# Linear recurrence with layer normalisation and top-one routed expert layer

A Trainium2 kernel in raw Bass, and a series of changes to it. Each change is traced through the code, then its result is given.

The first phase walks over groups of 256 tokens: VectorE takes statistics and runs the scan, ScalarE normalises `x_sb` in place, and TensorE transposes and multiplies split high and low float32r parts into PSUM. The sync engine streams `x_sb` and `w_stage` in through small rings and stores x, the recurrent output and the mean and inverse deviation into the DRAM tensor `rows`, while gpsimd adds up expert counts and scatters token ids into `slot_table`. The second phase gathers whole rows by expert into `row_sb`, which overlays the first phase's part of `work`, applies the expert matrix, SiLU, product and residual, and scatters the result to the output. Every engine has its own instruction stream, and explicit semaphores with counts by group or tile order all sharing between them.

## The inputs

The reference program's inputs, by name, type and shape:

~~~text
L0_attn_inputs: float32 [4, 2048, 512]
L0_attn_A: float32 [512]
L0_attn_BC: float32 [512, 512]
L0_ffn_gate_w: float32 [8, 512]
L0_ffn_expert_w: float32 [8, 512, 512]
~~~

## The kernel

This version passes the check below. Parts that the changes do not touch are left out, as marked.

~~~python
from contextlib import ExitStack
import numpy as np
import concourse.bass as bass
from concourse import mybir
ALU = mybir.AluOpType
ACT = mybir.ActivationFunctionType
AX = mybir.AxisListType
F32 = mybir.dt.float32
F32R = mybir.dt.float32r
BF16 = mybir.dt.bfloat16
I32 = mybir.dt.int32
P = 128
EPS = 1e-5
def bass_recurrent_routed(nc, x_in, a_in, bc_in, gate_in, expert_in, out):
    BATCH, SEQ, D = x_in.shape
    E = gate_in.shape[0]
    O = bc_in.shape[1]
    TOKENS = BATCH * SEQ
    CH = D // P
    TPG = 2
    GT = TPG * P
    GROUPS = TOKENS // GT
    GPB = SEQ // GT
    BLOCKS = E * CH
    TILES = TOKENS // P + E - 1
    XR = 4
    WR = 2
    RR = 6
    OR = 3
    LOOPS = TILES // RR - 1
    PAD = 16
    ROW = D + O + PAD
    TROWS = E * TOKENS // P + P
    LATE = 2
    LAST = (GROUPS - 1) % 2
    EMPTY = TOKENS
    assert D == O and BLOCKS == GROUPS and CH == 4 and WR == 2 and GPB % 4 == 0 and GROUPS % 4 == 0
    rows = nc.dram_tensor("token_rows", (TOKENS, ROW), F32).ap()
    table = nc.dram_tensor("slot_table", (TROWS, P), I32).ap()
    table_flat = table.rearrange("r q -> (r q)").unsqueeze(1)
    x_flat = x_in.rearrange("b s d -> (b s) d")
    x_g = x_flat.rearrange("(g t p) d -> g p t d", p=P, t=TPG)
    rows_g = rows.rearrange("(g t p) d -> g p t d", p=P, t=TPG)
    out_flat = out.rearrange("b s d -> (b s) d")
    w_e = expert_in.rearrange("e (f p) c -> e f p c", p=P)
    with ExitStack() as ctx:
        def sb(name, shape, dt):
            return ctx.enter_context(nc.sbuf_tensor(name, shape, dt))
        def sem(name):
            return ctx.enter_context(nc.semaphore(name))
        w_hi = sb("w_hi", [P, BLOCKS, D], F32R)
        w_lo = sb("w_lo", [P, BLOCKS, D], F32R)
        bc_hi = sb("bc_hi", [P, CH, O], F32R)
        bc_lo = sb("bc_lo", [P, CH, O], F32R)
        gate_hl = sb("gate_hl", [P, CH, 2 * E], F32R)
        a_col = sb("a_col", [P, CH], F32)
        split = sb("split", [P, 2, 2, CH * GT], F32R)
        xnt_split = sb("xnt_split", [P, 2, CH * GT], F32R)
        SIZES = {"x": XR * TPG * D, "hs": 2 * CH * GT, "s": 2 * TPG * (O + PAD), "w": WR * D}
        work = sb("work", [P, sum(SIZES.values())], F32)
        at = dict(zip(SIZES, np.cumsum([0, *SIZES.values()]).tolist()))
        def part(start, *shape):
            flat = work[:, start:start + int(np.prod(shape))]
            names = "abcd"[:len(shape)]
            if len(shape) == 1:
                return flat
            return flat.rearrange(f"p ({' '.join(names)}) -> p {' '.join(names)}", **dict(zip(names, shape)))
        x_sb = part(at["x"], XR, TPG, D)
        hs = part(at["hs"], 2, CH, GT)
        s_out = part(at["s"], 2, TPG, O + PAD)
        w_stage = part(at["w"], WR, D)
        hs_hi = [split[:, v, 0, :].rearrange("p (c n) -> p c n", c=CH) for v in range(2)]
        hs_lo = [split[:, v, 1, :].rearrange("p (c n) -> p c n", c=CH) for v in range(2)]
        xnt_hi, xnt_lo = [xnt_split[:, i, :].rearrange("p (c n) -> p c n", c=CH) for i in range(2)]
        gate_raw = work[0:E, at["hs"] + CH * GT:at["hs"] + CH * GT + D]
        bc_raw = part(at["s"], CH, O)
        empty_ids = part(at["x"] + (XR - 1) * TPG * D, TROWS).bitcast(I32)
        row_sb = part(0, RR, ROW)
        xn2 = part(RR * ROW, 2, D)
        o_sb = part(RR * ROW + 2 * D, OR, O)
        plan_at = RR * ROW + 2 * D + OR * O
        slot_tok = part(plan_at, TILES).bitcast(I32)
        assert plan_at >= at["w"] and plan_at + TILES <= sum(SIZES.values())
# ... lines 84 to 101 left out
        id_step = sb("id_step", [P, TPG], I32)
        stats = sb("stats", [P, 2, 6], F32)
        mv = sb("mv", [P, 4, TPG, 2], F32)
        std2 = sb("std2", [P, TPG], F32)
        half = sb("half", [P, TPG], F32)
        std = sb("std", [P, TPG], F32)
        shift = sb("shift", [P, 2, TPG], F32)
        eps_col = sb("eps_col", [P, 1], F32)
        top = sb("top", [P, TPG], F32)
        ranked = sb("ranked", [P, TPG, E], F32)
        first = sb("first", [P, TPG], F32)
        onehot = sb("onehot", [P, 2, TPG, E], BF16)
        placed = sb("placed", [P, TPG, E], F32)
        slot_id = sb("slot_id", [P, 4, TPG], I32)
        seen = sb("seen", [P, 2, TPG, E], BF16)
        tile_i = sb("tile_i", [P, 2, E], I32)
        tile_f = sb("tile_f", [P, E], F32)
        tile_cum = sb("tile_cum", [P, E], F32)
        done = sb("done", [P, E], F32)
        done_n = sb("done_n", [P, E], F32)
        j_col = sb("j_col", [P, 1], F32)
        pick = sb("pick", [P, 4], F32)
        blk_row = sb("blk_row", [P, 1], I32)
        tok_in = sb("tok_in", [P, RR, 1], I32)
        tok_out = sb("tok_out", [P, OR, 1], I32)
        def bank(name, n=1):
            return ctx.enter_context(nc.psum_tensor(name, [P, n, 512], F32))
        ps_xt = bank("ps_xt", 2)
        ps_s = bank("ps_s", 4)
        ps_gate = bank("ps_gate")
        ps_w = bank("ps_w")
        xt_ps = ps_xt[:, :, :].rearrange("p a b -> p (a b)").rearrange("p (c n) -> p c n", c=CH)
        score_ps = ps_gate[:, 0, 0:TPG * 2 * E].rearrange("p (t e) -> p t e", t=TPG)
        rank_ps = ps_gate[:, 0, 32:32 + TPG * E].rearrange("p (t e) -> p t e", t=TPG)
        gate_ps = ps_gate[:, 0, 64:64 + CH * E].rearrange("p (c e) -> p c e", c=CH)
        count_ps = ps_gate[:, 0, 96:96 + E]
        slot_ps = ps_gate[:, 0, 128:128 + P]
        part_ps = ps_gate[0:2 * E, 0, 256:256 + GT]
        w_ps = ps_w[:, 0, :]
        w_turned = w_ps.rearrange("p (k q) -> p k q", k=CH)
        x2_ps = [ps_xt[:, v, :] for v in range(2)]
        z_ps = [ps_s[:, v, :] for v in range(2)]
        g_ps = [ps_s[:, 2 + v, :] for v in range(2)]
        x_loaded = [sem(f"x_loaded{v}") for v in range(XR)]
        x_first = sem("x_first")
        x_copied = sem("x_copied")
        s_stored = [sem(f"s_stored{v}") for v in range(2)]
        a_loaded = sem("a_loaded")
        bc_loaded = sem("bc_loaded")
        gate_loaded = sem("gate_loaded")
        w_loaded = [sem(f"w_loaded{v}") for v in range(WR)]
        table_empty = sem("table_empty")
        id_stored = [sem(f"id_stored{u}") for u in range(4)]
        blk_loaded = sem("blk_loaded")
        row_loaded = [sem(f"row_loaded{u}") for u in range(RR)]
        out_stored = [sem(f"out_stored{u}") for u in range(OR)]
        const_ready = sem("const_ready")
        pad_ready = sem("pad_ready")
        j_row_ready = sem("j_row_ready")
        empty_ready = sem("empty_ready")
        bc_hi_done = sem("bc_hi_done")
        bc_last_hi = sem("bc_last_hi")
        bc_lo_done = sem("bc_lo_done")
        root_loaded = sem("root_loaded")
        silu_loaded = sem("silu_loaded")
        gate_turned = sem("gate_turned")
        gate_hi_done = sem("gate_hi_done")
        gate_ready = sem("gate_ready")
        stats_done = sem("stats_done")
        dev_step = sem("dev_step")
        var_ready = sem("var_ready")
        std_ready = sem("std_ready")
        shift_ready = sem("shift_ready")
        xn_ready = sem("xn_ready")
        xt_done = sem("xt_done")
        xnt_tail = sem("xnt_tail")
        xnt_head = sem("xnt_head")
        xnt_lo_done = sem("xnt_lo_done")
        scan_done = sem("scan_done")
        hi_done = sem("hi_done")
        lo_done = sem("lo_done")
        s_done = sem("s_done")
        s_taken = sem("s_taken")
        mv_taken = sem("mv_taken")
        mv_free = sem("mv_free")
        part_done = sem("part_done")
        part_copied = sem("part_copied")
        score_done = sem("score_done")
        gate_step = sem("gate_step")
        onehot_ready = sem("onehot_ready")
        seen_ready = sem("seen_ready")
        rank_done = sem("rank_done")
        slot_ready = sem("slot_ready")
        id_ready = sem("id_ready")
        w_ready = sem("w_ready")
        wt_done = sem("wt_done")
        w_hi_done = sem("w_hi_done")
        w_lo_done = sem("w_lo_done")
        count_done = sem("count_done")
        plan_step = sem("plan_step")
        blk_row_ready = sem("blk_row_ready")
        e_row_ready = sem("e_row_ready")
        blk_f_ready = sem("blk_f_ready")
        slot_turned = sem("slot_turned")
        slot_tok_ready = sem("slot_tok_ready")
        tok_in_ready = sem("tok_in_ready")
        tok_out_ready = sem("tok_out_ready")
        xn2_ready = sem("xn2_ready")
        x2_done = sem("x2_done")
        x2_hi_done = sem("x2_hi_done")
        x2_lo_done = sem("x2_lo_done")
        z_done = sem("z_done")
        silu_done = sem("silu_done")
        prod_done = sem("prod_done")
        o_ready = sem("o_ready")
        block = ctx.enter_context(nc.Block())
        def rounds(U, it, c, ring):
            return (U // ring) * it + c // ring
        def wait(engine, semaphore, count):
            if not (isinstance(count, int) and count <= 0):
                engine.wait_ge(semaphore, count)
        def block_of(whole, e, c):
            f = c % CH
            return whole[:, bass.ds(CH * (e + c // CH), CH), f * P:(f + 1) * P]
        @block.sync
        def _(sp):
            def load_x(it, c):
                nc.sync.dma_start(x_sb[:, c % XR], x_g[4 * it + c]).then_inc(x_loaded[c % XR], 16)
            def next_x(it, c):
                sp.wait_ge(xt_done, 4 * it + c + 1)
                load_x(it, c + XR)
            def copy_x(it, c):
                nc.sync.dma_start(rows_g[4 * it + c][:, :, 0:D], x_g[4 * it + c]).then_inc(x_copied, 16)
            def store_s(it, c):
                sp.wait_ge(s_taken, TPG * (4 * it + c + 1))
                sp.wait_ge(mv_taken, 4 * it + c + 1)
                nc.sync.dma_start(rows_g[4 * it + c][:, :, D:D + O + PAD], s_out[:, c % 2]).then_inc(s_stored[c % 2], 16)
            def load_w(it, c):
                wait(sp, wt_done, 4 * it + c - WR + 1)
                nc.sync.dma_start(w_stage[:, c % WR], w_e[it + c // CH, c % CH]).then_inc(w_loaded[c % WR], 16)
            nc.sync.dma_start(x_sb[:, 0, 0], x_g[0][:, 0]).then_inc(x_first, 16)
            nc.sync.dma_start(x_sb[:, 0, 1:], x_g[0][:, 1:]).then_inc(x_loaded[0], 16)
            nc.sync.dma_start(gate_raw, gate_in).then_inc(gate_loaded, 16)
            with nc.allow_non_contiguous_dma(reason="512 decay factors, once"):
                nc.sync.dma_start(a_col[:, :], a_in.rearrange("(c p) -> p c", p=P)).then_inc(a_loaded, 16)
            load_x(0, 1)
            nc.sync.dma_start(bc_raw, bc_in.rearrange("(c p) o -> p c o", p=P)).then_inc(bc_loaded, 16)
            load_x(0, 2)
            for c in range(WR):
                load_w(0, c)
            sp.wait_ge(empty_ready, 1)
            nc.sync.dma_start(table.rearrange("(p r) q -> p (r q)", p=P), empty_ids).then_inc(table_empty, 16)
            sp.wait_ge(table_empty, 16)
            load_x(0, XR - 1)
            sp.wait_ge(pad_ready, 1)
            with sp.Fori(0, GROUPS // 4 - 1) as it:
                for c in range(4):
                    next_x(it, c)
                    copy_x(it, c)
                    load_w(it, c + WR)
                    store_s(it, c)
            for c in range(GROUPS - 4, GROUPS):
                if c + WR < BLOCKS:
                    load_w(0, c + WR)
                    for i in range(2):
                        copy_x(0, 2 * c - (GROUPS - 4) + i)
                if c < GROUPS - 1:
                    store_s(0, c)
            sp.wait_ge(mv_taken, GROUPS)
            for t in range(TPG):
                sp.wait_ge(s_taken, TPG * (GROUPS - 1) + t + 1)
                nc.sync.dma_start(rows_g[GROUPS - 1][:, t, D:D + O + PAD], s_out[:, LAST, t]).then_inc(s_stored[LAST], 16)
        @block.gpsimd
        def _(pool):
            nc.gpsimd.memset(empty_ids, EMPTY).then_inc(empty_ready, 1)
            nc.gpsimd.memset(ident[:, :], 0.0).then_inc(const_ready, 1)
            nc.gpsimd.memset(before[:, :], 1.0).then_inc(const_ready, 1)
            nc.gpsimd.memset(ones[:, :], 1.0).then_inc(const_ready, 1)
            nc.gpsimd.memset(ones_f[:, :], 1.0).then_inc(const_ready, 1)
            nc.gpsimd.memset(id_step[:, :], 4 * GT).then_inc(const_ready, 1)
            nc.gpsimd.memset(eps_col[:, :], 4 * EPS).then_inc(const_ready, 1)
            nc.gpsimd.memset(seen[:, 0], 0.0).then_inc(const_ready, 1)
            nc.gpsimd.iota(prio[:, :, :], [[0, TPG], [-1, E]], base=E, channel_multiplier=0,
                           allow_small_or_imprecise_dtypes=True).then_inc(const_ready, 1)
            nc.gpsimd.iota(e_base[:, :, :], [[0, TPG], [TOKENS // P, E]], base=0, channel_multiplier=0,
                           allow_small_or_imprecise_dtypes=True).then_inc(const_ready, 1)
            nc.gpsimd.iota(j_col[:, :], [[0, 1]], base=0, channel_multiplier=1,
                           allow_small_or_imprecise_dtypes=True).then_inc(const_ready, 1)
            nc.gpsimd.iota(token_id[:, :, :], [[GT, 4], [P, TPG]], base=-4 * GT,
                           channel_multiplier=1).then_inc(const_ready, 1)
            pool.wait_ge(const_ready, 11)
            nc.gpsimd.affine_select(out=ident[:, :], in_=ident[:, :], compare_op=ALU.not_equal, fill=1.0,
                                    base=0, pattern=[[-1, P]], channel_multiplier=1).then_inc(const_ready, 1)
            nc.gpsimd.affine_select(out=before[:, :], in_=before[:, :], compare_op=ALU.is_gt, fill=0.0,
                                    base=0, pattern=[[1, P]], channel_multiplier=-1).then_inc(const_ready, 1)
            pool.wait_ge(const_ready, 13)
            def add_identity(it, c):
                w = w_stage[:, c % WR, (c % CH) * P:(c % CH + 1) * P]
                pool.wait_ge(w_loaded[c % WR], 16 * (rounds(4, it, c, WR) + 1))
                nc.gpsimd.tensor_tensor(w, w, ident[:, :], ALU.add).then_inc(w_ready, 1)
            def count(it, c):
                pool.wait_ge(onehot_ready, 4 * it + c + 1)
                wait(pool, rank_done, 4 * it + c)
                wait(pool, seen_ready, 4 * it + c)
                nc.gpsimd.tensor_tensor(seen[:, (c + 1) % 2], seen[:, c % 2], onehot[:, c % 2],
                                        ALU.add).then_inc(seen_ready, 1)
            def low_part(it, c):
                pool.wait_ge(hi_done, 4 * it + c + 1)
                wait(pool, s_done, TPG * (4 * it + c - 1))
                nc.gpsimd.tensor_tensor(hs_lo[c % 2], hs[:, c % 2], hs_hi[c % 2],
                                        ALU.subtract).then_inc(lo_done, 1)
            def next_ids(it, c):
                u = c % 4
                wait(pool, id_stored[u], 32 * rounds(4, it, c, 4))
                nc.gpsimd.tensor_tensor(token_id[:, u], token_id[:, u], id_step[:, :], ALU.add).then_inc(id_ready, 1)
            def scatter_ids(it, c):
                u = c % 4
                pool.wait_ge(table_empty, 16)
                pool.wait_ge(id_ready, 4 * it + c + 1)
                pool.wait_ge(slot_ready, 4 * it + c + 1)
                for t in range(TPG):
                    nc.gpsimd.indirect_dma_start(
                        out=table_flat, out_offset=bass.IndirectOffsetOnAxis(ap=slot_id[:, u, t:t + 1], axis=0),
                        in_=token_id[:, u, t:t + 1], in_offset=None,
                        bounds_check=E * TOKENS - 1, oob_is_err=False).then_inc(id_stored[u], 16)
            pool.wait_ge(bc_loaded, 16)
            nc.gpsimd.tensor_copy(bc_hi[:, CH - 1], bc_raw[:, CH - 1]).then_inc(bc_last_hi, 1)
            pool.wait_ge(bc_last_hi, 1)
            nc.gpsimd.tensor_tensor(bc_lo[:, CH - 1], bc_raw[:, CH - 1], bc_hi[:, CH - 1],
                                    ALU.subtract).then_inc(bc_lo_done, 1)
            add_identity(0, 0)
            pool.wait_ge(bc_lo_done, 2)
            nc.gpsimd.memset(s_out[:, :, :, O + 2:], 0.0).then_inc(pad_ready, 1)
            low_part(0, 0)
            next_ids(0, 0)
            add_identity(0, 1)
            def group(it, c, left=2):
                count(it, c)
                if left >= 1:
                    low_part(it, c + 1)
                    next_ids(it, c + 1)
                scatter_ids(it, c)
                if left >= 2:
                    add_identity(it, c + 2)
            for c in range(4):
                group(0, c)
            with pool.Fori(1, GROUPS // 4 - 1) as it:
                for c in range(4):
                    group(it, c)
            for c in range(GROUPS - 4, GROUPS):
                group(0, c, left=GROUPS - 1 - c)
            nc.gpsimd.iota(j_row, [[1, TILES]], base=0, channel_multiplier=0,
                           allow_small_or_imprecise_dtypes=True).then_inc(j_row_ready, 1)
            for u in range(4):
                pool.wait_ge(id_stored[u], 32 * (GROUPS // 4))
            pool.wait_ge(blk_row_ready, 1)
            nc.gpsimd.indirect_dma_start(
                out=blk_i, out_offset=None, in_=table,
                in_offset=bass.IndirectOffsetOnAxis(ap=blk_row[:, 0:1], axis=0),
                bounds_check=TROWS - 1, oob_is_err=False).then_inc(blk_loaded, 16)
            def gather(it, c):
                u = c % RR
                n = RR * it + c
                if not isinstance(it, int):
                    pool.to_reg(n - RR + 1)
                pool.wait_ge(x_copied, 16 * GROUPS)
                if isinstance(it, int) and n < RR:
                    pool.wait_ge(slot_tok_ready, 1)
                    tok = slot_tok[:, n:n + 1]
                else:
                    pool.wait_ge(tok_in_ready, n - RR + 1)
                    pool.wait_ge(o_ready, n - RR + 1)
                    tok = tok_in[:, u]
                nc.gpsimd.indirect_dma_start(
                    out=row_sb[:, u], out_offset=None, in_=rows,
                    in_offset=bass.IndirectOffsetOnAxis(ap=tok, axis=0),
                    bounds_check=TOKENS - 1, oob_is_err=False).then_inc(row_loaded[u], 16)
            def scatter(it, c):
                u = c % OR
                n = RR * it + c
                if not isinstance(it, int):
                    pool.to_reg(n + 1)
                pool.wait_ge(slot_tok_ready, 1)
                pool.wait_ge(tok_out_ready, n + 1)
                pool.wait_ge(o_ready, n + 1)
                nc.gpsimd.indirect_dma_start(
                    out=out_flat, out_offset=bass.IndirectOffsetOnAxis(ap=tok_out[:, u], axis=0),
                    in_=o_sb[:, u], in_offset=None,
                    bounds_check=TOKENS - 1, oob_is_err=False).then_inc(out_stored[u], 16)
            for v in range(2):
                pool.wait_ge(s_stored[v], 16 * (GROUPS // 2 + (TPG - 1 if v == LAST else 0)))
            for c in range(RR):
                gather(0, c)
            with pool.Fori(0, LOOPS) as it:
                for c in range(RR):
                    scatter(it, c)
                    gather(it, c + RR)
            for c in range(RR * LOOPS, TILES):
                scatter(0, c)
                if c + RR < TILES:
                    gather(0, c + RR)
            for u in range(OR):
                pool.wait_ge(out_stored[u], 16 * len(range(u, TILES, OR)))
        @block.scalar
        def _(act):
            def root(it, c):
                act.wait_ge(var_ready, 4 * it + c + 1)
                wait(act, shift_ready, 4 * it + c)
                nc.scalar.activation(std2[:, :], mv[:, c % 4, :, 1], ACT.Sqrt, bias=eps_col[:, 0:1],
                                     scale=4.0).then_inc(std_ready, 1)
            def normalise(it, c, t):
                if t == 0:
                    act.wait_ge(shift_ready, 4 * it + c + 1)
                xt = x_sb[:, c % XR, t]
                nc.scalar.activation(xt, xt, ACT.Identity, bias=shift[:, c % 2, t:t + 1],
                                     scale=mv[:, c % 4, t, 1:2]).then_inc(xn_ready, 1)
            def copy_tail(it, c):
                act.wait_ge(xt_done, 4 * it + c + 1)
                wait(act, part_done, 4 * it + c)
                nc.scalar.copy(xnt_hi[:, CH // 2:], xt_ps[:, CH // 2:]).then_inc(xnt_tail, 1)
            def copy_head(it, c):
                act.wait_ge(scan_done, CH * (4 * it + c) + CH // 2)
                nc.scalar.copy(xnt_hi[:, :CH // 2], xt_ps[:, :CH // 2]).then_inc(xnt_head, 1)
            def copy_parts(it, c):
                act.wait_ge(part_done, 4 * it + c + 1)
                wait(act, score_done, 4 * it + c)
                nc.scalar.copy(score_sb[:, :], part_ps).then_inc(part_copied, 1)
            def high_part(it, c):
                act.wait_ge(scan_done, CH * (4 * it + c + 1))
                wait(act, s_done, TPG * (4 * it + c - 1))
                nc.scalar.copy(hs_hi[c % 2], hs[:, c % 2]).then_inc(hi_done, 1)
            def block_high(it, c):
                act.wait_ge(wt_done, 4 * it + c + 1)
                nc.scalar.copy(block_of(w_hi, it, c), w_turned).then_inc(w_hi_done, 1)
            def take_s(it, c):
                v = c % 2
                wait(act, s_stored[v], 16 * rounds(4, it, c, 2))
                nc.scalar.copy(s_out[:, v, :, O:O + 2], mv[:, c % 4]).then_inc(mv_taken, 1)
                for t in range(TPG):
                    act.wait_ge(s_done, TPG * (4 * it + c) + t + 1)
                    nc.scalar.copy(s_out[:, v, t, 0:O], ps_s[:, 2 * v + t, :]).then_inc(s_taken, 1)
            act.wait_ge(const_ready, 13)
            nc.scalar.activation(warm[:, :], eps_col[:, 0:1], ACT.Sqrt).then_inc(root_loaded, 1)
            root(0, 0)
            act.wait_ge(gate_turned, 1)
            nc.scalar.copy(gate_hl[:, :, 0:E], gate_ps).then_inc(gate_hi_done, 1)
            normalise(0, 0, 0)
            normalise(0, 0, 1)
            root(0, 1)
            copy_tail(0, 0)
            copy_head(0, 0)
            act.wait_ge(bc_loaded, 16)
            nc.scalar.copy(bc_hi[:, :CH - 1], bc_raw[:, :CH - 1]).then_inc(bc_hi_done, 1)
            high_part(0, 0)
            copy_parts(0, 0)
            normalise(0, 1, 0)
            normalise(0, 1, 1)
            def group(it, c, left=3, start=False):
                if left >= LATE:
# ... lines 461 to 479 left out
            for c in range(4):
                group(0, c, start=(c == 0))
            with act.Fori(1, GROUPS // 4 - 1) as it:
                for c in range(4):
                    group(it, c)
# ... lines 485 to 487 left out
            for c in range(GROUPS - LATE, GROUPS):
                block_high(0, c)
            act.wait_ge(root_loaded, 1)
            nc.scalar.activation(warm[:, :], eps_col[:, 0:1], ACT.Silu).then_inc(silu_loaded, 1)
            def high_x2(it, c):
                act.wait_ge(x2_done, RR * it + c + 1)
                wait(act, z_done, RR * it + c - 1)
                nc.scalar.copy(x2_hi[c % 2], x2_ps[c % 2]).then_inc(x2_hi_done, 1)
            def silu(it, c):
                act.wait_ge(z_done, RR * it + c + 1)
                wait(act, prod_done, RR * it + c - 1)
                nc.scalar.activation(g_ps[c % 2], z_ps[c % 2], ACT.Silu).then_inc(silu_done, 1)
            def ids_in(it, c):
                wait(act, row_loaded[c % RR], 16 * rounds(RR, it, c, RR))
                nc.scalar.copy(tok_in[:, c % RR], slot_tok[:, bass.ds(RR * it + c, 1)]).then_inc(tok_in_ready, 1)
            def ids_out(it, c):
                wait(act, out_stored[c % OR], 16 * rounds(RR, it, c, OR))
                nc.scalar.copy(tok_out[:, c % OR], slot_tok[:, bass.ds(RR * it + c, 1)]).then_inc(tok_out_ready, 1)
            def tile(it, c, ahead=True):
                silu(it, c)
                high_x2(it, c + 2)
                ids_out(it, c)
                if ahead:
                    ids_in(it, c + RR)
            act.wait_ge(slot_tok_ready, 1)
            high_x2(0, 0)
            high_x2(0, 1)
            for c in range(RR):
                tile(0, c)
            with act.Fori(1, LOOPS) as it:
                for c in range(RR):
                    tile(it, c)
# ... lines 520 to 525 left out
        def _(dve):
            U = GPB
            def statistics(it, c, start=False):
                if start:
                    dve.wait_ge(x_first, 16)
                else:
                    dve.wait_ge(x_loaded[c % XR], 16 * (rounds(U, it, c, XR) + 1))
                for t in range(TPG):
                    if start and t == 1:
                        dve.wait_ge(x_loaded[0], 16)
                    last = nc.vector.bn_stats(stats[:, t, :], x_sb[:, c % XR, t])
                last.then_inc(stats_done, 1)
            def variance(it, c):
                for t in range(TPG):
                    last = nc.vector.bn_aggr(mv[:, c % 4, t], stats[:, t, :])
                last.then_inc(var_ready, 1)
            def scan(it, c):
                n = U * it + c
                v = c % 2
                dve.wait_ge(xt_done, n + 1)
                wait(dve, lo_done, n - 1)
                wait(dve, scan_done, CH * n)
                for k in range(CH):
                    if k == CH // 2:
                        dve.wait_ge(xnt_tail, n + 1)
                    start = 0.0 if c % GPB == 0 else hs[:, 1 - v, k, GT - 1:GT]
                    nc.vector.tensor_tensor_scan(hs[:, v, k, :], a_col[:, k:k + 1].to_broadcast([P, GT]),
                                                 xt_ps[:, k, :], start, ALU.mult, ALU.add).then_inc(scan_done, 1)
            def deviation(it, c, step):
# ... lines 555 to 567 left out
                elif step == 3:
                    dve.wait_ge(dev_step, 4 * n + 3)
                    nc.vector.reciprocal(m[:, :, 1], std[:, :]).then_inc(dev_step, 1)
                else:
                    dve.wait_ge(dev_step, 4 * n + 4)
                    wait(dve, xn_ready, TPG * (n - 1))
                    nc.vector.scalar_tensor_tensor(shift[:, c % 2], m[:, :, 0], -1.0, m[:, :, 1], ALU.mult,
                                                   ALU.mult).then_inc(shift_ready, 1)
            def low_xnt(it, c):
                n = U * it + c
                dve.wait_ge(xnt_head, n + 1)
                wait(dve, part_done, n)
                nc.vector.tensor_tensor(xnt_lo, xt_ps, xnt_hi, ALU.subtract).then_inc(xnt_lo_done, 1)
            def place(it, c, step):
                n = U * it + c
                u = c % 4
                if step == 0:
                    dve.wait_ge(rank_done, n + 1)
                    nc.vector.tensor_tensor(placed[:, :, :], rank_ps, onehot[:, c % 2], ALU.mult).then_inc(gate_step, 1)
                else:
                    dve.wait_ge(gate_step, 5 * n + 5)
                    wait(dve, id_stored[u], 32 * rounds(U, it, c, 4))
                    with nc.allow_low_precision(reason="one whole number below 2**24 and zeros: the sum is exact"):
                        nc.vector.tensor_reduce(slot_id[:, u], placed[:, :, :], AX.X, ALU.add).then_inc(slot_ready, 1)
# ... lines 592 to 627 left out
            def block_low(it, c):
                n = U * it + c
                dve.wait_ge(w_hi_done, n + 1)
                nc.vector.tensor_tensor(block_of(w_lo, U // CH * it, c), w_turned, block_of(w_hi, U // CH * it, c),
                                        ALU.subtract).then_inc(w_lo_done, 1)
# ... lines 633 to 647 left out
            nc.vector.tensor_tensor(bc_lo[:, :CH - 1], bc_raw[:, :CH - 1], bc_hi[:, :CH - 1],
                                    ALU.subtract).then_inc(bc_lo_done, 1)
            route(0, 0, False, behind=False)
            def group(it, c, left=3, start=False):
# ... lines 652 to 681 left out
            def step(ins, k):
                ins.then_inc(plan_step, 1)
                dve.wait_ge(plan_step, k)
# ... lines 685 to 710 left out
            def normalise(it, c):
                row = row_sb[:, c % RR]
                dve.wait_ge(row_loaded[c % RR], 16 * (rounds(RR, it, c, RR) + 1))
                wait(dve, x2_done, RR * it + c - 1)
                nc.vector.tensor_scalar(xn2[:, c % 2], row[:, 0:D], row[:, D + O:D + O + 1], row[:, D + O + 1:D + O + 2],
                                        ALU.subtract, ALU.mult).then_inc(xn2_ready, 1)
            def low_x2(it, c):
                dve.wait_ge(x2_hi_done, RR * it + c + 1)
                nc.vector.tensor_tensor(x2_lo[c % 2], x2_ps[c % 2], x2_hi[c % 2],
                                        ALU.subtract).then_inc(x2_lo_done, 1)
            def product(it, c):
                dve.wait_ge(silu_done, RR * it + c + 1)
                wait(dve, out_stored[c % OR], 16 * rounds(RR, it, c, OR))
                nc.vector.tensor_tensor(o_sb[:, c % OR], row_sb[:, c % RR, D:D + O], g_ps[c % 2],
                                        ALU.mult).then_inc(prod_done, 1)
            def residual(it, c):
                dve.wait_ge(prod_done, RR * it + c + 1)
                nc.vector.tensor_tensor(o_sb[:, c % OR], o_sb[:, c % OR], row_sb[:, c % RR, 0:D],
                                        ALU.add).then_inc(o_ready, 1)
            def tile(it, c, ahead=3):
                if ahead >= 3:
                    normalise(it, c + 3)
                if ahead >= 2:
                    low_x2(it, c + 2)
                product(it, c)
                residual(it, c)
# ... lines 737 to 749 left out
        def _(pe):
            pe.wait_ge(const_ready, 13)
            def turn_x(it, c):
                wait(pe, scan_done, CH * (4 * it + c))
                wait(pe, xnt_lo_done, 4 * it + c)
                for t in range(TPG):
                    pe.wait_ge(xn_ready, TPG * (4 * it + c) + t + 1)
                    for k in range(CH):
                        last = nc.tensor.transpose(xt_ps[:, k, t * P:(t + 1) * P],
                                                   x_sb[:, c % XR, t, k * P:(k + 1) * P], ident[:, :])
                last.then_inc(xt_done, 1)
            def score_parts(it, c):
                pe.wait_ge(xnt_lo_done, 4 * it + c + 1)
                wait(pe, slot_ready, 4 * it + c - 1)
                wait(pe, onehot_ready, 4 * it + c)
                for k in range(CH):
                    nc.tensor.matmul(part_ps, gate_hl[:, k], xnt_hi[:, k], start=(k == 0), stop=False)
                    last = nc.tensor.matmul(part_ps, gate_hl[:, k], xnt_lo[:, k], start=False, stop=(k == CH - 1))
                last.then_inc(part_done, 1)
            def scores(it, c):
                for t in range(TPG):
                    last = nc.tensor.transpose(score_ps[:, t], score_sb[:, t * P:(t + 1) * P],
                                               ident[0:2 * E, 0:2 * E])
                last.then_inc(score_done, 1)
# ... lines 774 to 788 left out
            def turn_w(it, c):
                pe.wait_ge(w_ready, 4 * it + c + 1)
                wait(pe, w_lo_done, 4 * it + c)
                for k in range(CH):
                    last = nc.tensor.transpose(w_ps[:, k * P:(k + 1) * P],
                                               w_stage[:, c % WR, k * P:(k + 1) * P], ident[:, :])
                last.then_inc(wt_done, 1)
            def product_hi(it, c, t):
                v = c % 2
                if t == 0:
                    pe.wait_ge(hi_done, 4 * it + c + 1)
                    wait(pe, s_taken, TPG * (4 * it + c - 1))
                for k in range(CH):
                    left = hs_hi[v][:, k, t * P:(t + 1) * P]
                    nc.tensor.matmul(ps_s[:, 2 * v + t], left, bc_hi[:, k], start=(k == 0), stop=False)
                    nc.tensor.matmul(ps_s[:, 2 * v + t], left, bc_lo[:, k], start=False, stop=False)
            def product_lo(it, c, t):
                v = c % 2
                pe.wait_ge(lo_done, 4 * it + c + 1)
                for k in range(CH):
                    last = nc.tensor.matmul(ps_s[:, 2 * v + t], hs_lo[v][:, k, t * P:(t + 1) * P], bc_hi[:, k],
                                            start=False, stop=(k == CH - 1))
                last.then_inc(s_done, 1)
            def keep_warm(idle_bank, times):
                for _ in range(times):
                    nc.tensor.transpose(idle_bank[:, 0:P], ident[:, :], ident[:, :])
# ... lines 815 to 827 left out
            turn_x(0, 1)
            pe.wait_ge(bc_lo_done, 2)
            def group(it, c, turned=False, weights=True):
                if not turned:
                    turn_x(it, c + 1)
                product_hi(it, c, 0)
                product_hi(it, c, 1)
                score_parts(it, c + 1)
                product_lo(it, c, 0)
                ranks(it, c)
                scores(it, c + 1)
                product_lo(it, c, 1)
                if weights:
                    turn_w(it, c + 1)
# ... lines 842 to 865 left out
            def turn_x2(it, c):
                v = c % 2
                pe.wait_ge(xn2_ready, RR * it + c + 1)
                wait(pe, x2_lo_done, RR * it + c - 1)
                for k in range(CH):
                    last = nc.tensor.transpose(x2_ps[v][:, k * P:(k + 1) * P], xn2[:, v, k * P:(k + 1) * P],
                                               ident[:, :])
                last.then_inc(x2_done, 1)
            def expert(it, c, e):
                v = c % 2
                pe.wait_ge(x2_lo_done, RR * it + c + 1)
                wait(pe, silu_done, RR * it + c - 1)
                for k in range(CH):
                    hi, lo = x2_hi[v][:, k * P:(k + 1) * P], x2_lo[v][:, k * P:(k + 1) * P]
                    wh, wl = w_hi[:, e * CH + k], w_lo[:, e * CH + k]
                    nc.tensor.matmul(z_ps[v], hi, wh, start=(k == 0), stop=False)
                    nc.tensor.matmul(z_ps[v], hi, wl, start=False, stop=False)
                    last = nc.tensor.matmul(z_ps[v], lo, wh, start=False, stop=(k == CH - 1))
                last.then_inc(z_done, 1)
            def tile(it, c, ahead=True):
                e = nc.tensor.value_load(e_row[0:1, bass.ds(RR * it + c, 1)], min_val=0, max_val=E - 1)
                if ahead:
                    turn_x2(it, c + 1)
                expert(it, c, e)
# ... lines 890 to 899 left out
_INS = ["L0_attn_inputs", "L0_attn_A", "L0_attn_BC", "L0_ffn_gate_w", "L0_ffn_expert_w"]
def kernel(**inputs):
# ... lines 902 to 907 left out
    for name in _INS:
        a = _np.ascontiguousarray(inputs[name])
        arrays[f"in_{name}_dram"] = a
        args.append(nc.dram_tensor(f"in_{name}_dram", a.shape, _mybir.dt.from_np(a.dtype), kind="ExternalInput").ap())
    shape = inputs["L0_attn_inputs"].shape
    out = nc.dram_tensor("out_0_dram", shape, _mybir.dt.float32, kind="ExternalOutput").ap()
# ... lines 914 to 917 left out
~~~

## The check

Each version is built for the chip and then run in the instruction-level simulator with its race detector on. The run must end, and the outputs must be finite and agree with the reference within bounds. A version can fail by a data race (a PSUM bank conflict among them), a semaphore race, a deadlock, NaN or inf, wrong values, a read of memory that it has not written, or a refusal by the build. The simulator fills memory that was never written with NaN and refuses most reads of bytes that still belong to an earlier tile.

## Change 1, to the kernel above

~~~diff
--- before.py
+++ after.py
@@ -253,7 +253,6 @@
             nc.sync.dma_start(table.rearrange("(p r) q -> p (r q)", p=P), empty_ids).then_inc(table_empty, 16)
             sp.wait_ge(table_empty, 16)
             load_x(0, XR - 1)
-            sp.wait_ge(pad_ready, 1)
             with sp.Fori(0, GROUPS // 4 - 1) as it:
                 for c in range(4):
                     next_x(it, c)
~~~

The change removes the sync engine's wait on `pad_ready` before its main loop, while the gpsimd memset of the `s_out` pad columns stays. Two things are to be checked: whether the `s_taken` and `mv_taken` waits in `store_s` order each store after that memset through `low_part`, `lo_done` and `s_done`, and whether `next_x`, `copy_x` and `load_w` touch only buffers that their own waits guard.

On gpsimd, `nc.gpsimd.memset(s_out[:, :, :, O + 2:], 0.0)` covers both `s_out` slots and stands ahead of `low_part(0, 0)`. The Trainium skill, GPSIMD Engine Reference, states that a core starts an instruction after finishing its share of the previous one, and that completion needs all eight cores. Both instructions span 128 partitions, so `lo_done` at 1 means that every zero is in place. `product_lo` waits for `lo_done` before raising `s_done`, `take_s` waits for `s_done` before raising `s_taken`, and `store_s` for group 0 needs `s_taken` at 2. Every store therefore follows the memset; the copy behind `mv_taken` writes only columns `O` and `O + 1`.

With n = 4 * it + c, `next_x` refills a slot of `x_sb` at `xt_done` n + 1, after that group's last transpose. `copy_x` moves `x_g` into columns 0 to 511 of `rows`, which `gather` reads at `x_copied` 16 * GROUPS. `load_w` for block n + 2 waits for `wt_done` n + 1, when `turn_w` has read that slot. None of them touches `s_out`.

Verdict: it passes the check.

Result: the version passed the check.

## Change 2, to the kernel above

~~~diff
--- before.py
+++ after.py
@@ -145,6 +145,7 @@
         x_loaded = [sem(f"x_loaded{v}") for v in range(XR)]
         x_first = sem("x_first")
         x_copied = sem("x_copied")
+        x_stored = [sem(f"x_stored{v}") for v in range(XR)]
         s_stored = [sem(f"s_stored{v}") for v in range(2)]
         a_loaded = sem("a_loaded")
         bc_loaded = sem("bc_loaded")
@@ -232,6 +233,9 @@
                 load_x(it, c + XR)
             def copy_x(it, c):
                 nc.sync.dma_start(rows_g[4 * it + c][:, :, 0:D], x_g[4 * it + c]).then_inc(x_copied, 16)
+            def store_x(it, c):
+                sp.wait_ge(x_loaded[c % XR], 16 * (rounds(4, it, c, XR) + 1))
+                nc.sync.dma_start(rows_g[4 * it + c][:, :, 0:D], x_sb[:, c % XR]).then_inc(x_stored[c % XR], 16)
             def store_s(it, c):
                 sp.wait_ge(s_taken, TPG * (4 * it + c + 1))
                 sp.wait_ge(mv_taken, 4 * it + c + 1)
@@ -253,18 +257,20 @@
             nc.sync.dma_start(table.rearrange("(p r) q -> p (r q)", p=P), empty_ids).then_inc(table_empty, 16)
             sp.wait_ge(table_empty, 16)
             load_x(0, XR - 1)
+            for c in range(XR - 1):
+                copy_x(0, c)
             sp.wait_ge(pad_ready, 1)
             with sp.Fori(0, GROUPS // 4 - 1) as it:
                 for c in range(4):
                     next_x(it, c)
-                    copy_x(it, c)
+                    store_x(it, c + XR - 1)
                     load_w(it, c + WR)
                     store_s(it, c)
             for c in range(GROUPS - 4, GROUPS):
+                if c + XR - 1 < GROUPS:
+                    store_x(0, c + XR - 1)
                 if c + WR < BLOCKS:
                     load_w(0, c + WR)
-                    for i in range(2):
-                        copy_x(0, 2 * c - (GROUPS - 4) + i)
                 if c < GROUPS - 1:
                     store_s(0, c)
             sp.wait_ge(mv_taken, GROUPS)
@@ -364,7 +370,9 @@
                 n = RR * it + c
                 if not isinstance(it, int):
                     pool.to_reg(n - RR + 1)
-                pool.wait_ge(x_copied, 16 * GROUPS)
+                pool.wait_ge(x_copied, 16 * (XR - 1))
+                for v in range(XR):
+                    pool.wait_ge(x_stored[v], 16 * (GROUPS // XR - (1 if v < XR - 1 else 0)))
                 if isinstance(it, int) and n < RR:
                     pool.wait_ge(slot_tok_ready, 1)
                     tok = slot_tok[:, n:n + 1]
@@ -411,6 +419,7 @@
                                      scale=4.0).then_inc(std_ready, 1)
             def normalise(it, c, t):
                 if t == 0:
+                    wait(act, x_stored[c % XR], 16 * (rounds(4, it, c, XR) - (1 if c % XR < XR - 1 else 0) + 1))
                     act.wait_ge(shift_ready, 4 * it + c + 1)
                 xt = x_sb[:, c % XR, t]
                 nc.scalar.activation(xt, xt, ACT.Identity, bias=shift[:, c % 2, t:t + 1],
~~~

The change fills most of the x columns of `rows` from `x_sb` through `store_x` instead of from `x_g`, with `x_stored` semaphores awaited in `normalise` and `gather`. Two things are to be checked: whether each `x_stored` count holds the in-place write in `normalise` until that group's `store_x` has read the slot, and whether the waits of `store_x`, `store_s` and `normalise` form no cycle.

Group n uses slot n % 4. `store_x` takes groups 3 to GROUPS - 2 in the loop and GROUPS - 1 in the tail, each once. In slots 0 to 2 the stores up to group n number n // 4, and `normalise` awaits 16 * (n // 4), which `wait` skips for groups 0 to 2, filled by `copy_x`. Slot 3 has n // 4 + 1 stores, and that many are awaited. Each in-place write follows its own store, and the totals in `gather` match.

Ahead of `store_x` for group n + 3 with n at least 1, sync waits at most for `xt_done` n + 1, `wt_done` n and, through `store_s`, `take_s` of group n - 1. On TensorE `turn_w` of block n - 1 and `turn_x` of group n precede `product_lo` of n - 1, so a finished `take_s` of n - 1 satisfies all three. That `take_s` reads the `mv` slot that `variance` of n + 3 rewrites for `normalise` of n + 3, so, as the kernel above passes, it precedes that `normalise` on ScalarE's queue, which the Trainium skill (PSUM — Partial Sum Buffer) calls strict FIFO. Group 3 needs `pad_ready` and `xt_done` 1, which rest on the `bc_hi` copy and `normalise` of group 0, all ahead of `normalise(0, 1, 0)`. Every wait points to earlier scalar work, so no cycle closes.

Verdict: it passes the check.

Result: the version passed the check.

## Change 3, on top of change 2

~~~diff
--- before.py
+++ after.py
@@ -29,7 +29,7 @@
     OR = 3
     LOOPS = TILES // RR - 1
     PAD = 16
-    ROW = D + O + PAD
+    ROW = D + O + 4 * PAD
     TROWS = E * TOKENS // P + P
     LATE = 2
     LAST = (GROUPS - 1) % 2
~~~

The change widens each row of `rows` and `row_sb` from `D + O + PAD` to `D + O + 4 * PAD` columns, leaving the stores as they are. Two things are to be checked: whether every column of `rows` that `gather` reads has been written, and whether `row_sb`, `xn2`, `o_sb` and `slot_tok` at their new offsets fit in `work` and overlay only buffers no longer in use.

`CH == 4` and `D == O` make both 512, so `ROW` grows from 1040 to 1088. `copy_x` and `store_x` write `0:D`, columns 0 to 511 of `rows`. `store_s` and the two closing stores write `D:D + O + PAD`, columns 512 to 1039. Columns 1040 to 1087, 48 in every row, are passed over. `gather` has `in_=rows` and fills the full width of `row_sb[:, u]`, so its first call moves 48 columns per row that still hold the simulator's NaN.

In `work`, 9280 columns long, `row_sb` ends at 6528, `xn2` at 7552 and `o_sb` at `plan_at` = 9088, above `at["w"]` = 8256. TILES is 9E - 1, and `score_ps` below column 32 limits E to 8, so `slot_tok` ends by 9159. The buffers fit and keep to regions that they overlaid already, with gathers held behind `s_stored`.

`normalise`, `product` and `residual` take columns 0 to 1025 only, so on a chip the stray bits would reach no result. The check still meets NaN in that first gather.

Verdict: it produces NaN or inf.

Result: the version produced NaN or inf.

~~~text
NonfiniteError: token_rows has 6144 nan elements, 4.411764705882353% of the runs that the gather moves
~~~

## Change 4, on top of change 2

~~~diff
--- before.py
+++ after.py
@@ -259,7 +259,6 @@
             load_x(0, XR - 1)
             for c in range(XR - 1):
                 copy_x(0, c)
-            sp.wait_ge(pad_ready, 1)
             with sp.Fori(0, GROUPS // 4 - 1) as it:
                 for c in range(4):
                     next_x(it, c)
~~~

The change removes the sync engine's wait on `pad_ready` between the first `copy_x` calls and the main loop. Two things are to be checked: whether `next_x`, `store_x` and `load_w`, free to issue earlier, are each held by their own semaphores, and whether the chain from `low_part` through `lo_done`, `s_done` and `s_taken` places the gpsimd memset of `s_out` before every `store_s`.

Let n = 4 * it + c. `next_x` refills slot n % 4 at `xt_done` n + 1, after that group's transposes; these follow `normalise`, which waited for the group's `x_stored` count, so the slot's earlier store is over too. `store_x` for group n + 3 waits for `x_loaded` of its slot at 16 * ((n + 3) // 4 + 1), that group's own load, and writes rows apart from groups 0 to 2, which `copy_x` fills. `load_w` for block n + 2 waits for `wt_done` n + 1, when `turn_w` has read the slot. Each is held without `pad_ready`.

The memset of `s_out` covers both slots and precedes `low_part(0, 0)` on gpsimd, both over 128 partitions. The Trainium skill, GPSIMD Engine Reference, has each core finish its share before starting the next instruction, and completion needs all eight cores. So `lo_done` at 1 implies the zeros. `product_lo` needs it to raise `s_done`, `take_s` needs `s_done` to raise `s_taken`, and the first `store_s` needs `s_taken` at 2. Every store reads written pads.

Verdict: it passes the check.

Result: the version passed the check.
